# Transformer layers: differential, local and diffusion attention with a mixture of experts

A Trainium2 kernel in Tile, and a series of changes to it. Each change is traced through the code, then its result is given.

The kernel keeps eight sequences of 512 tokens by 256 features in the SBUF tile `x` and passes them through four stages: `diff`, `local`, `diffusion` and `experts`. Each stage opens its own pools; TensorE does products and transposes into PSUM, ScalarE the activations, VectorE and GpSimd the norms and elementwise work, and DMA queues move rows. Side work is written as generators that a `Between` object advances one step per call, so that norms, projections and feed-forward parts are emitted between the attention slots. In `local`, the tuple `slots` sets how many steps of `rotated` (r) and `gated` (g) run in each of eight slots per layer and sequence. Tile's dependency tracking orders reads and writes of the same bytes, and a tile's slot is reused only after all accesses of its earlier holder.

## The inputs

The reference program's inputs, by name, type and shape:

~~~text
L0_attn_X: float32 [8, 512, 256]
L0_attn_Wq: float32 [512, 256]
L0_attn_Wk: float32 [512, 256]
L0_attn_Wv: float32 [512, 256]
L0_attn_Wo: float32 [256, 512]
L0_attn_lq1: float32 [16, 16]
L0_attn_lk1: float32 [16, 16]
L0_attn_lq2: float32 [16, 16]
L0_attn_lk2: float32 [16, 16]
L0_attn_rms_scale: float32 [32]
L0_ffn_wqkv: float32 [2, 256, 1536]
L0_ffn_q_scale: float32 [2, 64]
L0_ffn_k_scale: float32 [2, 64]
L0_ffn_wo: float32 [2, 512, 256]
L0_ffn_ln_g: float32 [2, 256]
L0_ffn_ln_b: float32 [2, 256]
L0_ffn_w1: float32 [2, 256, 1364]
L0_ffn_b1: float32 [2, 1364]
L0_ffn_w2: float32 [2, 682, 256]
L0_ffn_b2: float32 [2, 256]
L1_attn_Wqk_t: float32 [256, 256]
L1_attn_Wv_t: float32 [256, 256]
L1_attn_Wo_t: float32 [256, 256]
L1_attn_tau_t: float32 [16, 1, 1]
L1_attn_Wqk_c: float32 [256, 256]
L1_attn_Wv_c: float32 [256, 256]
L1_attn_Wo_c: float32 [256, 256]
L1_attn_tau_c: float32 [8, 1, 1]
L1_attn_ln1_w: float32 [256]
L1_attn_ln1_b: float32 [256]
L1_attn_ln2_w: float32 [256]
L1_attn_ln2_b: float32 [256]
L1_attn_gamma1: float32 [256]
L1_attn_gamma2: float32 [256]
L1_ffn_gate_w: float32 [256, 8]
L1_ffn_w1: float32 [8, 256, 512]
L1_ffn_b1: float32 [8, 512]
L1_ffn_ln1_g: float32 [8, 512]
L1_ffn_ln1_b: float32 [8, 512]
L1_ffn_w2: float32 [8, 512, 256]
L1_ffn_b2: float32 [8, 256]
L1_ffn_ln_g: float32 [256]
L1_ffn_ln_b: float32 [256]
~~~

## The kernel

This version passes the check below. Parts that the changes do not touch are left out, as marked.

~~~python
from contextlib import ExitStack
import numpy as np
import concourse.bass as bass
import concourse.tile as tile
from concourse import mybir
from concourse._compat import with_exitstack
F32 = mybir.dt.float32
BF16 = mybir.dt.bfloat16
AF = mybir.ActivationFunctionType
ALU = mybir.AluOpType
AX = mybir.AxisListType
PSUM = bass.MemoryType.PSUM
P = 128
NB = 8
NT = 4
S = P * NT
D = 256
DC = D // P
EPS = 1e-5
NEG = -3.0e38
AH = 16
FH = 8
FL = 2
HID = int(D * 4 * 2 / 3)
HCH = [(m, min(P, HID - m)) for m in range(0, HID, P)]
TH = 16
CH = 8
NE = 8
EH = 2 * D
EC = EH // P
PARTS = 2
CAP = NB // PARTS * S
TILES = 2 * CAP // P + NE
ROWS = NE * CAP + NE * P
C_WIDTHS = dict(ID=P, G=P, MASK=5 * P, BLK=P, ONE=P, TIE=NE * NE, K16=1, SA=1, SB=1, EPS=1, K0=1, H0=1, H1=1, B32=P, TRI=P,
                CAP=NE, STEP=CAP // P, TILE=TILES)
C_N = sum(C_WIDTHS.values())
# ... lines 38 to 80 left out
class Between:
    def __init__(self):
        self.work = []
    def add(self, parts, first=False):
        self.work.insert(0 if first else len(self.work), parts)
    def __call__(self):
        if self.work and next(self.work[0], self) is self:
            self.work.pop(0)
    def end(self):
        while self.work:
            self()
class Net:
    def __init__(self, tc, a, out):
        self.tc, self.nc, self.a, self.out = tc, tc.nc, a, out
        self.flip = 0
    def begin(self, ctx):
        nc = self.nc
        keep = ctx.enter_context(self.tc.tile_pool(name="keep", bufs=1))
        self.const = keep.tile([P, C_N], F32, name="const", tag="const")
        nc.sync.dma_start(self.const, self.a["const"])
        self.ident = self.const[:, C_ID:C_ID + P]
        self.mhalf = keep.tile([P, 64], F32, name="mhalf", tag="mhalf")
        nc.gpsimd.memset(self.mhalf, -0.5)
        self.x = keep.tile([P, NB * NT, D], F32, name="x", tag="x")
        xin = self.a["L0_attn_X"].rearrange("b (t p) d -> p b t d", p=P)
        for b in range(NB):
            nc.sync.dma_start(self.x[:, b * NT:(b + 1) * NT, :], xin[:, b])
    def xb(self, b):
        return self.x[:, b * NT:(b + 1) * NT, :]
    def copy(self, out, in_):
        self.flip ^= 1
        if self.flip:
            self.nc.scalar.copy(out, in_)
        else:
            self.nc.vector.tensor_copy(out, in_)
    def power(self, out, in_, mul, add):
        nc = self.nc
        nc.gpsimd.tensor_scalar(out, in_, mul, add, ALU.mult, ALU.add)
        nc.gpsimd.tensor_tensor(out, out, self.mhalf[:, :out.shape[1]], ALU.pow)
    def norm(self, pool, srcs, outs):
        nc, n = self.nc, len(srcs)
        mv = pool.tile([P, n, 2], F32, name="mv", tag=f"mv{n}", bufs=3)
        st = pool.tile([P, n, 6], F32, name="st", tag=f"st{n}", bufs=3)
        for i, s in enumerate(srcs):
            nc.vector.bn_stats(st[:, i, :], s)
        for i in range(n):
            nc.vector.bn_aggr(mv[:, i, :], st[:, i, :])
        rs = pool.tile([P, n], F32, name="rs", tag=f"rs{n}", bufs=3)
        self.power(rs, mv[:, :, 1], 1.0, EPS)
        for i, (s, o) in enumerate(zip(srcs, outs)):
            nc.vector.tensor_scalar(o, s, mv[:, i, 0:1], rs[:, i:i + 1], ALU.subtract, ALU.mult)
    def norm_rows(self, pool, src, out):
        self.norm(pool, [src[:, t, :] for t in range(NT)], [out[:, t, :] for t in range(NT)])
    def turned(self, ps, src, dst, scale=None, bias=None):
        nc = self.nc
        for c in range(src.shape[2] // P):
            pt = ps.tile([P, S], F32, name="pt", tag="ps")
            for t in range(NT):
                nc.tensor.transpose(pt[:, t * P:(t + 1) * P], src[:, t, c * P:(c + 1) * P], self.ident)
            if scale is None:
                self.copy(dst[:, c, :], pt)
            else:
                nc.scalar.activation(dst[:, c, :], pt, AF.Identity, bias=bias[:, c:c + 1], scale=scale[:, c:c + 1])
    def mm(self, out, pairs):
        for i, (l, r) in enumerate(pairs):
            self.nc.tensor.matmul(out, lhsT=l, rhs=r, start=i == 0, stop=i == len(pairs) - 1)
    def project(self, ps, lhs, rhs, use, first=range(0, NT, 2)):
        for t0 in first:
            pp = ps.tile([P, 2, D], F32, name="pp", tag="ps")
# ... lines 150 to 152 left out
    def column(self, pool, src, n, tag):
        t = pool.tile([P, n], F32, name=tag, tag=tag)
        self.nc.sync.dma_start(t, src.rearrange("(c p) -> p c", p=P))
        return t
    def row(self, pool, src, n, tag):
        t = pool.tile([P, n], F32, name=tag, tag=tag)
        self.nc.sync.dma_start(t, src.partition_broadcast(P))
        return t
    def tok(self, t):
        return slice(t * P, (t + 1) * P)
    def load_diff(self, ctx):
        nc, a = self.nc, self.a
        w = ctx.enter_context(self.tc.tile_pool(name="wdiff", bufs=1))
        self.wq = w.tile([P, DC, 512], F32, name="wq", tag="wq")
        self.wk = w.tile([P, DC, 512], F32, name="wk", tag="wk")
        self.wv = w.tile([P, DC, 512], F32, name="wv", tag="wv")
        self.wo = w.tile([P, 4, D], F32, name="wo", tag="wo")
        for t, n in ((self.wv, "wvT"), (self.wq, "wqT"), (self.wk, "wkT"), (self.wo, "woT")):
            nc.sync.dma_start(t, a[n].rearrange("(c p) f -> p c f", p=P))
        rms = w.tile([P, 1], F32, name="rms", tag="rms")
        for g in range(4):
            nc.sync.dma_start(rms[32 * g:32 * g + 32, :], a["L0_attn_rms_scale"].unsqueeze(1))
        for c in range(4):
            nc.vector.tensor_scalar(self.wo[:, c, :], self.wo[:, c, :], rms, 1.0 - 0.8, ALU.mult, ALU.mult)
        lam = []
        for i in "12":
            q = w.tile([P, AH, 16], F32, name="lq" + i, tag="lq" + i)
            k = w.tile([P, AH, 16], F32, name="lk" + i, tag="lk" + i)
            nc.sync.dma_start(q, a["L0_attn_lq" + i].partition_broadcast(P))
            nc.sync.dma_start(k, a["L0_attn_lk" + i].partition_broadcast(P))
            nc.vector.tensor_mul(q, q, k)
            s = w.tile([P, AH], F32, name="ls" + i, tag="ls" + i)
            nc.vector.tensor_reduce(s, q, AX.X, ALU.add)
            nc.scalar.activation(s, s, AF.Exp)
            lam.append(s)
        nlam = w.tile([P, AH], F32, name="nlam", tag="nlam")
        nc.vector.tensor_sub(nlam, lam[1], lam[0])
        nc.vector.tensor_scalar_add(nlam, nlam, -0.8)
        self.nlam = w.tile([P, 4], F32, name="nlam4", tag="nlam4")
        for i in range(4):
            g = slice(32 * i, 32 * i + 32)
            nc.vector.tensor_copy(self.nlam[g, :], nlam.rearrange("p (q i) -> p q i", i=4)[g, :, i])
        self.spread = self.spreads(w)
    def spreads(self, pool):
        s = []
        for i in range(2):
            t = pool.tile([P, NT, 4, 32], F32, name=f"spread{i}", tag=f"spread{i}")
# ... lines 200 to 202 left out
    def maxima(self, ps, sp):
        pm = ps.tile([P, S], F32, name="pm", tag="ps")
# ... lines 205 to 207 left out
    def diff(self, nb):
        with ExitStack() as ctx:
            pool = lambda n, b, **k: ctx.enter_context(self.tc.tile_pool(name=n, bufs=b, **k))
# ... lines 211 to 215 left out
            ones = self.const[:, C_ONE:C_ONE + 32]
            own = self.const[:, C_MASK:C_MASK + P].unsqueeze(1).to_broadcast([P, 2, P])
            column = lambda c: self.const[:, c:c + 1]
            def rows(b):
                h = wk.tile([P, NT, D], F32, name="h", tag="h", bufs=1)
                self.norm_rows(small, self.xb(b), h)
                between.add(prepare(b, h))
            def prepare(b, h):
                hT = wk.tile([P, DC, S], F32, name="hT", tag="hT")
                self.turned(ps, h, hT)
                v = wk.tile([P, NT, AH, 32], F32, name="v", tag="v")
                seqs[b] = hT, v
                for t in range(NT):
                    yield
                    pv = ps.tile([P, AH, 32], F32, name="pv", tag="ps")
                    self.mm(pv.rearrange("p h e -> p (h e)"),
                            [(hT[:, c, self.tok(t)], self.wv[:, c, :]) for c in range(DC)])
                    nc.scalar.copy(v[:, t], pv)
            def queries(n):
                b, r = divmod(n // 2, 4)
                hT = seqs[b][0]
                pq = ps.tile([P, S], F32, name="pq", tag="ps")
                self.mm(pq, [(self.wq[:, c, self.tok(r)], hT[:, c, :]) for c in range(DC)])
                for i, c in enumerate((C_H0, C_H1)):
                    q = wk.tile([P, S], F32, name=f"qT{i}", tag=f"qT{i}")
                    nc.scalar.activation(q, pq, AF.Copy, scale=column(c))
                    qk[n + i] = [q]
            def keys(n):
                b, r = divmod(n // 2, 4)
                hT = seqs[b][0]
                pk = ps.tile([P, S], F32, name="pk", tag="ps")
                self.mm(pk, [(self.wk[:, c, self.tok(r)], hT[:, c, :]) for c in range(DC)])
                for i, (c, one) in enumerate(((C_H0, C_K16), (C_H1, C_K0))):
                    k = wk.tile([P, S], F32, name=f"kT{i}", tag=f"kT{i}")
                    nc.scalar.activation(k, pk, AF.Identity, bias=column(one), scale=column(c))
                    qk[n + i].append(k)
            def slot(m, e):
                if m is not None:
# ... lines 254 to 256 left out
                    sc = psm.tile([P, 2, S], F32, name="sc", tag="sc")
# ... lines 258 to 260 left out
                if e is not None:
                    n, k, h0 = e
                    qT, kT = qk[n]
                    if (n, k) not in es:
                        es[n, k] = wk.tile([P, 4, S - k * P], F32, name=f"e{k}", tag=f"e{k}")
                    x = es[n, k]
                    sa = pse.tile([P, 2, S], F32, name="sa", tag="sa")
# ... lines 268 to 279 left out
            def lower(n):
                qT = qk[n][0]
                nc.vector.tensor_add(qT, qT, self.maxima(ps, self.spread[n % 2]))
            def values(n, k):
                b, r = divmod(n // 2, 4)
                if k == 0:
                    pos[n] = ps.tile([P, S], F32, name="po", tag="ps")
# ... lines 287 to 293 left out
                if k == 2:
                    got[n] = wk.tile([P, S], F32, name=f"oc{n % 2}", tag=f"oc{n % 2}")
# ... lines 296 to 299 left out
            def divide(n):
                b, r = divmod(n // 2, 4)
                x = es.pop((n, 0))
                pn = ps.tile([P, S], F32, name="pn", tag="ps")
                for g in range(4):
                    nc.tensor.matmul(pn[group(g), :], lhsT=ones, rhs=x[:, g, :], start=True, stop=True)
                rec = wk.tile([P, S], F32, name="rec", tag="rec")
# ... lines 307 to 309 left out
                if n % 2:
                    oc = got.pop(n - 1)
                    nc.vector.tensor_add(oc, oc, got.pop(n))
                    sq = wk.tile([P, S], F32, name="sq", tag="sq", bufs=1)
                    nc.gpsimd.tensor_mul(sq, oc, oc)
                    between.add(heads(n // 2, oc, sq), first=True)
            def heads(m, oc, sq):
                b, r = divmod(m, 4)
                if r == 0:
                    outs[b] = wk.tile([P, 4, S], F32, name="oT", tag="oT")
                pr = ps.tile([P, S], F32, name="pr", tag="ps")
                self.mm(pr, [(self.const[:, C_B32:C_B32 + P], sq)])
                rs = wk.tile([P, S], F32, name="rs", tag="rs", bufs=1)
                nc.scalar.activation(rs, pr, AF.Ln, bias=column(C_EPS))
                nc.scalar.activation(rs, rs, AF.Exp, scale=-0.5)
                nc.gpsimd.tensor_mul(outs[b][:, r, :], oc, rs)
                if r == 3:
                    between.add(finish(b))
                return
                yield
            def finish(b):
                oT = outs.pop(b)
                for t in range(NT):
                    if t:
                        yield
                    pp = ps.tile([P, D], F32, name="pp", tag="ps")
                    self.mm(pp, [(oT[:, c, self.tok(t)], self.wo[:, c, :]) for c in range(4)])
                    z = wk.tile([P, D], F32, name="z", tag="z")
                    self.norm(small, [pp], [z])
                    xs = self.xb(b)[:, t, :]
                    nc.gpsimd.tensor_add(xs, xs, z)
            between = Between()
            nc.scalar.preload_act_table_set("natural_log_exp_and_others")
            total = 8 * nb
            rows(0)
            between.end()
# ... lines 346 to 348 left out
            def unit(s, o, tiles):
                n, j = divmod(s, 8)
                return (n, tiles[j // 2], o ^ 2 * (j % 2)) if 0 <= n < total else None
            order = ((2, (0,)), (3, (1, 3)), (4, (2,)))
            for s in range(8 * (total + 3)):
# ... lines 354 to 375 left out
    def load_projections(self, w, l):
        nc, a = self.nc, self.a
        g = {}
        g["qkv"] = w.tile([P, DC, 1536], F32, name=f"qkv{l}", tag="qkv")
        nc.sync.dma_start(g["qkv"], a["L0_ffn_wqkv"][l].rearrange("(c p) f -> p c f", p=P))
        g["rot"] = w.tile([P, 4, NT, 64], F32, name=f"rot{l}", tag="rot")
        nc.sync.dma_start(g["rot"].rearrange("p k t e -> p (k t e)"), a["rotary"])
        for k, n in ((0, "L0_ffn_q_scale"), (1, "L0_ffn_k_scale")):
            s = w.tile([P, 2, 64], F32, name=f"s{l}{k}", tag=f"s{k}")
            nc.sync.dma_start(s[:, 0, :], a[n][l].partition_broadcast(P))
            for i in range(2):
                nc.sync.dma_start(s[:, 1, 32 * i:32 * i + 32], a[n][l][32 - 32 * i:64 - 32 * i].partition_broadcast(P))
            for i in range(2):
                t = g["rot"][:, 2 * i + k]
                nc.gpsimd.tensor_mul(t, t, s[:, i, :].unsqueeze(1).to_broadcast([P, NT, 64]))
        return g
    def load_local(self, w, l):
        nc, a = self.nc, self.a
        g = {}
        g["wo"] = w.tile([P, 4, D], F32, name=f"lwo{l}", tag="wo")
        nc.sync.dma_start(g["wo"], a["L0_ffn_wo"][l].rearrange("(c p) f -> p c f", p=P))
        g["w1"] = w.tile([P, DC, 2 * HID], F32, name=f"lw1{l}", tag="w1")
        nc.sync.dma_start(g["w1"], a["L0_ffn_w1"][l].rearrange("(c p) f -> p c f", p=P))
        n, full = len(HCH), HID // P
        g["w2"] = w.tile([P, n, D], F32, name=f"lw2{l}", tag="w2")
        nc.sync.dma_start(g["w2"][:, :full, :], a["L0_ffn_w2"][l][:full * P].rearrange("(c p) f -> p c f", p=P))
        nc.sync.dma_start(g["w2"][:HID - full * P, full, :], a["L0_ffn_w2"][l][full * P:])
        g["b1"] = w.tile([P, 2, n], F32, name=f"lb1{l}", tag="b1")
        for i in range(2):
            b1 = a["L0_ffn_b1"][l][i * HID:(i + 1) * HID]
            with nc.allow_non_contiguous_dma(reason="a bias"):
                nc.sync.dma_start(g["b1"][:, i, :full], b1[:full * P].rearrange("(c p) -> p c", p=P))
                nc.sync.dma_start(g["b1"][:HID - full * P, i, full:], b1[full * P:].unsqueeze(1))
        with nc.allow_non_contiguous_dma(reason="a scale"):
            g["g"] = self.column(w, a["L0_ffn_ln_g"][l], DC, "lg")
            g["b"] = self.column(w, a["L0_ffn_ln_b"][l], DC, "lb")
        g["b2"] = self.row(w, a["L0_ffn_b2"][l], D, "lb2")
        return g
    def local(self, nb, early, first):
        with ExitStack() as ctx:
            pool = lambda n, b, **k: ctx.enter_context(self.tc.tile_pool(name=n, bufs=b, **k))
# ... lines 417 to 419 left out
            nc = self.nc
            proj, rest = {0: first}, {0: self.load_local(w, 0)}
            saved = [dram.tile([P, NT, D], F32, name=f"saved{b}", tag=f"saved{b}") for b in range(nb)]
            combos = [(l, b) for l in range(FL) for b in range(nb)]
            qkv, weights, sums, attended = {}, {}, {}, {}
            two = lambda name: big.tile([P, 2, S], F32, name=name, tag="big")
            def begin(b):
                nc.sync.dma_start(saved[b], self.xb(b))
                self.norm_rows(small, self.xb(b), self.xb(b))
            def flipped(src, dsts, scale=None, bias=None):
                pt = two("lpt")
                for c in range(DC):
                    for t in range(NT):
                        nc.tensor.transpose(pt[:, c, self.tok(t)], src[:, t, self.tok(c)], self.ident)
                for c, dst in enumerate(dsts):
                    if scale is None:
                        self.copy(dst, pt[:, c, :])
                    else:
                        nc.scalar.activation(dst, pt[:, c, :], AF.Identity, bias=bias[:, c:c + 1], scale=scale[:, c:c + 1])
            def rotated(c):
                l, b = combos[c]
                if l not in proj:
                    proj[l] = self.load_projections(early, l)
                g, y = proj[l], self.xb(b)
                hT = wk.tile([P, DC, S + 1], F32, name="lhT", tag="hT")
                nc.gpsimd.memset(hT[:, 1, 0:1], 0.0)
                flipped(y, (hT[:, 0, 0:S], hT[:, 1, 1:S + 1]))
                qT = wk.tile([P, 4, S], F32, name="lqT", tag="qT")
                kT = wk.tile([P, 4, S], F32, name="lkT", tag="kT")
                v = wk.tile([P, NT, 512], F32, name="lv", tag="lv")
                qkv[c] = qT, kT, v
                rows = {}
                def heads(t):
                    pp = two("lqk")
                    for i in range(2):
                        self.mm(pp[:, i, :], [(hT[:, c, self.tok(t)], g["qkv"][:, c, i * 512:(i + 1) * 512]) for c in range(DC)])
                    pp = pp.rearrange("p i (h e) -> p i h e", e=64)
                    sq = wk.tile([P, 2, FH, 64], F32, name="lsq", tag="lsq")
                    nc.scalar.activation(sq, pp, AF.Square)
                    ss = small.tile([P, 2, FH], F32, name="ss", tag="ss")
                    nc.vector.tensor_reduce(ss, sq, AX.X, ALU.add)
                    sf = ss.rearrange("p i h -> p (i h)")
                    nc.vector.tensor_scalar_max(sf, sf, 1e-24)
                    nc.gpsimd.tensor_tensor(sf, sf, self.mhalf[:, :2 * FH], ALU.pow)
                    cos, sin = (g["rot"][:, 2 * k:2 * k + 2, t, :].unsqueeze(2) for k in range(2))
                    over = wk.tile([P, 2, FH, 64], F32, name="over", tag="lsq")
                    for lo, hi in ((0, 32), (32, 0)):
                        nc.vector.tensor_mul(over[:, :, :, lo:lo + 32], pp[:, :, :, hi:hi + 32],
                                             sin[:, :, :, lo:lo + 32].to_broadcast([P, 2, FH, 32]))
                    qk = wk.tile([P, 2, FH, 64], F32, name="qk", tag="qk")
                    nc.vector.tensor_mul(qk, pp, cos.to_broadcast([P, 2, FH, 64]))
                    nc.gpsimd.tensor_add(qk, qk, over)
                    nc.gpsimd.tensor_mul(qk, qk, ss.unsqueeze(3).to_broadcast([P, 2, FH, 64]))
                    rows[t] = qk
                def turn(t):
                    pt = two("lpt")
                    x = rows.pop(t).rearrange("p i h e -> p (i h e)")
                    for i in range(8):
                        nc.tensor.transpose(pt[:, i // 4, self.tok(i % 4)], x[:, self.tok(i)], self.ident)
                    for i, dst in enumerate((qT, kT)):
                        self.copy(dst[:, :, self.tok(t)], pt[:, i, :].rearrange("p (c q) -> p c q", q=P))
                def values(t0):
                    pv = two("lpv")
                    for i in range(2):
                        self.mm(pv[:, i, :], [(hT[:, c, self.tok(t0 + i)], g["qkv"][:, c, 1024:]) for c in range(DC)])
                    nc.scalar.copy(v[:, t0:t0 + 2, :], pv)
                for f, t in ((heads, 0), (heads, 1), (values, 0), (turn, 0), (heads, 2), (turn, 1),
                             (heads, 3), (values, 2), (turn, 2), (turn, 3)):
                    yield
                    f(t)
            def scores(c, u):
# ... lines 491 to 499 left out
                p = wk.tile([P, 2, S], F32, name="lp", tag="lp")
                c1 = C_MASK + (P if j else 0)
                nc.vector.tensor_add(p[:, :, :n], sc[:, :, :n], self.const[:, c1:c1 + n].unsqueeze(1).to_broadcast([P, 2, n]))
                nm = small.tile([P, 2, 2], F32, name="lnm", tag="lnm")
                if j:
                    nc.vector.tensor_reduce(nm, p.rearrange("p i (w k) -> p i w k", k=2 * P), AX.X, ALU.max, negate=True)
                else:
                    nc.vector.tensor_reduce(nm[:, :, 0], p[:, :, 0:P], AX.X, ALU.max, negate=True)
                    nc.vector.tensor_reduce(nm[:, :, 1], p[:, :, P:n], AX.X, ALU.max, negate=True)
                rs = small.tile([P, 2, 2], F32, name="lrs", tag="lrs")
                for i in range(2):
                    for k, (c0, t, k0, m) in enumerate(parts):
                        x = p[:, i, c0:c0 + m * P]
                        nc.scalar.activation(x, x, AF.Exp, bias=nm[:, i, k:k + 1], accum_out=rs[:, i, k:k + 1])
                nc.vector.reciprocal(rs, rs)
                if j:
                    x = p.rearrange("p i (w k) -> p i w k", k=2 * P)
                    nc.gpsimd.tensor_mul(x, x, rs.unsqueeze(3).to_broadcast([P, 2, 2, 2 * P]))
                else:
                    for k, (c0, t, k0, m) in enumerate(parts):
                        x = p[:, :, c0:c0 + m * P]
                        nc.gpsimd.tensor_mul(x, x, rs[:, :, k].unsqueeze(2).to_broadcast([P, 2, m * P]))
                weights[c, u] = p
            def turned(c, u):
                p = weights.pop((c, u))
                h, j = divmod(u, 2)
                if j == 0:
                    sums[c, h] = wk.tile([P, 2, 896], F32, name="lpT", tag="lpT")
                n = 384 if j == 0 else 512
                pt = two("lpt")
                for i in range(2):
                    for k in range(n // P):
                        nc.tensor.transpose(pt[:, i, self.tok(k)], p[:, i, self.tok(k)], self.ident)
                self.copy(sums[c, h][:, :, 384 * j:384 * j + n], pt[:, :, :n])
            def attend(c, h):
                v = qkv[c][2]
                if h == 0:
                    attended[c] = wk.tile([P, 4, S], F32, name="loT", tag="loT", bufs=1)
                pT = sums.pop((c, h))
                po = two("lpo")
                for t in range(NT):
                    for k in range(max(t - 1, 0), t + 1):
                        for i in range(2):
                            nc.tensor.matmul(po[64 * i:64 * i + 64, 0, self.tok(t)], lhsT=v[:, k, (2 * h + i) * 64:(2 * h + i) * 64 + 64],
                                             rhs=pT[:, i, self.tok(t + k)], start=k == max(t - 1, 0), stop=k == t)
                nc.scalar.copy(attended[c][:, h, :], po[:, 0, :])
            def gated(c):
                l, b = combos[c]
                if l not in rest:
                    rest[l] = self.load_local(w, l)
                g, y = rest[l], self.xb(b)
                oT = attended.pop(c)
                pp = two("lpp").rearrange("p i (t d) -> p (i t) d", d=D)
                for t in range(NT):
                    self.mm(pp[:, t, :], [(oT[:, i, self.tok(t)], g["wo"][:, i, :]) for i in range(4)])
                nc.vector.tensor_add(y, y, pp)
                hs = wk.tile([P, NT, D], F32, name="hs", tag="hs", bufs=1)
                nc.gpsimd.memset(hs[0:1, 0, P:D], 0.0)
                nc.scalar.dma_start(hs[1:P, :, P:D], y[0:P - 1, :, P:D])
                nc.scalar.dma_start(hs[0:1, 1:NT, P:D], y[P - 1:P, 0:NT - 1, P:D])
                nc.gpsimd.tensor_copy(hs[:, :, 0:P], y[:, :, 0:P])
                self.norm_rows(small, hs, hs)
                nc.gpsimd.tensor_add(y, y, g["b2"].unsqueeze(1).to_broadcast([P, NT, D]))
                yield
                hT = wk.tile([P, DC, S + 1], F32, name="ghT", tag="hT")
                flipped(hs, (hT[:, 0, 0:S], hT[:, 1, 0:S]), g["g"], g["b"])
                u = wk.tile([P, len(HCH), S], F32, name="u", tag="u", bufs=1)
                yield
                for m, (m0, n) in enumerate(HCH):
                    pa = two("lpa")
                    for i in (1, 0):
                        self.mm(pa[:n, i, :], [(g["w1"][:, c, i * HID + m0:i * HID + m0 + n], hT[:, c, 0:S]) for c in range(DC)])
                    gl = wk.tile([P, S], F32, name="gl", tag="gl")
                    nc.scalar.activation(gl[:n, :], pa[:n, 1, :], AF.Gelu, bias=g["b1"][:n, 1, m:m + 1])
                    nc.vector.scalar_tensor_tensor(u[:n, m, :], pa[:n, 0, :], g["b1"][:n, 0, m:m + 1], gl[:n, :], ALU.add, ALU.mult)
                    if m % 3 == 2:
                        yield
                for t0 in range(0, NT, 2):
                    if t0:
                        yield
                    pp = two("lpp").rearrange("p i (t d) -> p (i t) d", d=D)
                    for t in range(2):
                        self.mm(pp[:, t, :], [(u[:n, m, self.tok(t0 + t)], g["w2"][:n, m, :]) for m, (_, n) in enumerate(HCH)])
                    nc.vector.tensor_add(y[:, t0:t0 + 2, :], y[:, t0:t0 + 2, :], pp[:, 0:2, :])
                if l == FL - 1:
                    xs = wk.tile([P, NT, D], F32, name="lx", tag="hs", bufs=1)
                    nc.sync.dma_start(xs, saved[b])
                    self.norm_rows(small, y, y)
                    nc.gpsimd.tensor_add(y, y, xs)
            first, second = Between(), Between()
            r, g = first, second
            total = len(combos)
            for b in range(min(2, nb)):
                begin(b)
            r.add(rotated(0))
            r.end()
            slots = ((g, r), (g, r), (g,), (r, r, r), (g, r, r), (g,), (r, r, r), (g, r))
            for c in range(total + 1):
                if c + 1 < total:
                    r.add(rotated(c + 1))
                for u, calls in enumerate(slots):
                    if c < total:
                        scores(c, u)
                    if u == 2 and c:
                        g.add(gated(c - 1))
                    half = (len(calls) + 1) // 2
                    for f in calls[:half]:
                        f()
                    before = (c, u - 1) if u else (c - 1, 7)
                    if before in weights:
                        turned(*before)
                    for f in calls[half:]:
                        f()
                    if before[1] % 2 and (before[0], before[1] // 2) in sums:
                        attend(before[0], before[1] // 2)
                    if u == 5 and c + 2 < nb:
                        begin(c + 2)
                qkv.pop(c - 1, None)
            r.end()
            g.end()
    def load_diffusion(self, ctx):
        nc, a = self.nc, self.a
        w = ctx.enter_context(self.tc.tile_pool(name="wdiffusion", bufs=1))
        g = self.dw = {}
        for k, n, f in (("qk", "wqktT", 512), ("v", "L1_attn_Wv_t", D), ("o", "L1_attn_Wo_t", D), ("cqk", "L1_attn_Wqk_c", D),
                        ("cv", "wvcT", D), ("co", "L1_attn_Wo_c", D)):
            g[k] = w.tile([P, DC, f], F32, name="dw" + k, tag="dw" + k)
# ... lines 627 to 630 left out
        with nc.allow_non_contiguous_dma(reason="scales"):
# ... lines 632 to 634 left out
            tau = w.tile([P, 4], F32, name="tau", tag="tau")
# ... lines 636 to 638 left out
            g["ct"] = w.tile([P, DC], F32, name="ctau", tag="ctau")
# ... lines 640 to 643 left out
        for k, c in (("sa", C_SA), ("sb", C_SB)):
            g[k] = w.tile([P, 4], F32, name="d" + k, tag="d" + k)
# ... lines 646 to 648 left out
        for i in range(2):
            t = w.tile([P, NT, TH, 32], F32, name=f"tv{i}", tag=f"tv{i}")
# ... lines 651 to 653 left out
    def diffusion(self, nb):
        with ExitStack() as ctx:
            pool = lambda n, b, **k: ctx.enter_context(self.tc.tile_pool(name=n, bufs=b, **k))
# ... lines 657 to 661 left out
            def prepare(b):
                y = wk.tile([P, NT, D], F32, name="ty", tag="ty", bufs=3)
                self.norm_rows(small, self.xb(b), y)
                h = wk.tile([P, NT, D], F32, name="th", tag="th", bufs=1)
                self.norm_rows(small, y, h)
                yield
                hT = wk.tile([P, DC, S], F32, name="thT", tag="thT")
# ... lines 669 to 676 left out
            def queries(n):
                b, r = divmod(n, 4)
                hT = state[b][1]
                pp = ps.tile([P, S], F32, name="tqk", tag="ps")
                self.mm(pp, [(g["qk"][:, c, self.tok(r)], hT[:, c, :]) for c in range(DC)])
                kT = wk.tile([P, S], F32, name="tkT", tag="tkT", bufs=3)
                nc.scalar.activation(kT, pp, AF.Identity, bias=self.const[:, C_K16:C_K16 + 1])
                sq = wk.tile([P, S], F32, name="tsq", tag="tsq", bufs=1)
                nc.gpsimd.tensor_mul(sq, kT, kT)
                qT = wk.tile([P, S], F32, name="tqT", tag="tqT", bufs=3)
                nc.gpsimd.tensor_scalar(qT, kT, g["sa"][:, r:r + 1], g["sb"][:, r:r + 1], ALU.mult, ALU.add)
                qk[n] = qT, kT, sq
            def squares(n):
                qT, kT, sq = qk[n]
                pq = ps.tile([P, S], F32, name="tq2", tag="ps")
                self.mm(pq, [(self.const[:, C_G:C_G + P], sq)])
                nc.vector.tensor_add(kT, kT, pq)
            def lower(n):
                qT = qk[n][0]
                nc.vector.tensor_add(qT, qT, self.maxima(ps, self.spread[n % 2]))
            def slot(m, e):
                if m is not None:
                    n, t, g0 = m
                    qT, kT, _ = qk[n]
                    sc = big.tile([P, 2, S], F32, name="tsc", tag="big")
# ... lines 702 to 704 left out
                if e is not None:
                    n, k, h0 = e
                    qT, kT, _ = qk[n]
                    if (n, k) not in es:
                        es[n, k] = wk.tile([P, 4, S], F32, name="te", tag="te", bufs=4)
                    sa = big.tile([P, 2, S], F32, name="tsa", tag="big")
# ... lines 711 to 719 left out
            def sums(n, k):
                b, r = divmod(n, 4)
                if k == 0:
                    pos[n] = ps.tile([P, S], F32, name="tpo", tag="ps")
# ... lines 724 to 727 left out
                if k == NT - 1:
                    oc = wk.tile([P, S], F32, name="toc", tag="toc")
                    nc.scalar.copy(oc, pos.pop(n))
                    outs[n] = oc
            def divide(n):
                b, r = divmod(n, 4)
                if r == 0:
                    outs["o", b] = wk.tile([P, NT, TH, 16], F32, name="to", tag="to")
                oc = outs.pop(n)
                pt = ps.tile([P, NT, 4, 32], F32, name="tpt", tag="ps")
                for t in range(NT):
                    nc.tensor.transpose(pt[:, t].rearrange("p h e -> p (h e)"), oc[:, self.tok(t)], self.ident)
                rec = small.tile([P, NT, 4], F32, name="trec", tag="trec")
# ... lines 741 to 743 left out
            def finish(b):
                y = state.pop(b)[0]
                o = outs.pop(("o", b))
                oT = wk.tile([P, DC, S], F32, name="toT", tag="toT", bufs=1)
                self.turned(ps, o.rearrange("p t h e -> p t (h e)"), oT)
                yield
                def add(t0, pp):
                    nc.vector.tensor_add(y[:, t0:t0 + 2, :], y[:, t0:t0 + 2, :], pp)
                for t0 in range(0, NT, 2):
                    self.project(ps, lambda t: [oT[:, c, self.tok(t)] for c in range(DC)], [g["o"][:, c, :] for c in range(DC)], add, [t0])
                    yield
                h = wk.tile([P, NT, D], F32, name="th", tag="th", bufs=1)
                self.norm_rows(small, y, h)
                yield
                hT = wk.tile([P, DC, S], F32, name="chT", tag="chT", bufs=1)
                self.turned(ps, h, hT, g["g2"], g["b2"])
                yield
                qk = wk.tile([P, NT, D], F32, name="cqk", tag="cqk", bufs=1)
# ... lines 762 to 765 left out
                pd = ps.tile([P, DC, P], F32, name="cpd", tag="ps")
                for i in range(DC):
                    self.mm(pd[:, i, :], [(qk[:, t, self.tok(i)], qk[:, t, self.tok(i)]) for t in range(NT)])
                dot = small.tile([P, DC, P], F32, name="dot", tag="dot", bufs=1)
                nc.vector.tensor_copy(dot, pd)
                dg = small.tile([P, DC, P], F32, name="dg", tag="dg", bufs=1)
                nc.gpsimd.tensor_mul(dg, dot, self.ident.unsqueeze(1).to_broadcast([P, DC, P]))
                yield
                pr = ps.tile([P, DC, P], F32, name="cpr", tag="ps")
# ... lines 775 to 779 left out
                nm = small.tile([P, DC], F32, name="cnm", tag="cnm")
                nc.vector.tensor_reduce(nm, dot, AX.X, ALU.max, negate=True)
                rs = small.tile([P, DC], F32, name="crs", tag="crs")
# ... lines 783 to 787 left out
                pw = ps.tile([P, DC, D], F32, name="cpw", tag="ps")
                for i in range(DC):
                    self.mm(pw[:, i, :], [(dot[:, i, :], g["co"][:, i, :])])
                wc = wk.tile([P, DC, D], F32, name="wc", tag="wc", bufs=1)
                self.copy(wc, pw)
                yield
                pv = ps.tile([P, DC, D], F32, name="cpv", tag="ps")
                for i in range(DC):
                    self.mm(pv[:, i, :], [(g["cv"][:, c, self.tok(i)], wc[:, c, :]) for c in range(DC)])
                wv = wk.tile([P, DC, D], F32, name="wvc", tag="wvc", bufs=1)
# ... lines 798 to 832 left out
    def scratch(self, ctx):
        nc = self.nc
        dram = ctx.enter_context(self.tc.tile_pool(name="rows", bufs=1, space=bass.MemoryType.DRAM))
        self.rows = [[dram.tile([ROWS, D], F32, name=f"{n}rows{i}", tag=f"{n}rows{i}") for n in "xy"] for i in range(PARTS)]
    def clear_rows(self, ctx):
        nc = self.nc
        w = ctx.enter_context(self.tc.tile_pool(name="zero", bufs=1))
        z = w.tile([P, 4 * D], F32, name="zero", tag="zero")
        nc.gpsimd.memset(z, 0.0)
        for x in sum(self.rows, []):
            for r in range(0, ROWS, 4 * P):
                nc.sync.dma_start(x[r:r + 4 * P].rearrange("(p r) d -> p (r d)", r=4), z)
    def load_experts(self, ctx):
        nc, a = self.nc, self.a
        w = ctx.enter_context(self.tc.tile_pool(name="wexp", bufs=1))
        g = self.ew = {}
        g["gate"] = w.tile([P, DC, NE], F32, name="gate", tag="gate")
        nc.sync.dma_start(g["gate"], a["L1_ffn_gate_w"].rearrange("(c p) f -> p c f", p=P))
        g["w1"] = w.tile([P, NE, DC, EH], F32, name="ew1", tag="ew1")
        g["w2"] = w.tile([P, NE, EC, D], F32, name="ew2", tag="ew2")
        g["b"] = w.tile([P, NE, EH + D], F32, name="ebias", tag="ebias")
        g["n"] = w.tile([P, NE, 2, EC], F32, name="enorm", tag="enorm")
# ... lines 855 to 865 left out
    def experts(self, nb):
        with ExitStack() as ctx:
            pool = lambda n, b, **k: ctx.enter_context(self.tc.tile_pool(name=n, bufs=b, **k))
# ... lines 869 to 879 left out
            def row(c, n):
                return self.const[:, c:c + n]
            def gate(b):
                part = b // per
                xf = wk.tile([P, NT, D], F32, name="xf", tag="xf", bufs=NB)
                self.norm_rows(small, self.xb(b), xf)
                yield
                xT = wk.tile([P, DC, S], F32, name="xT", tag="xz")
                self.turned(ps, xf, xT)
                yield
                pg = ps.tile([P, NT, NE], F32, name="pg", tag="ps")
                for t in range(NT):
                    self.mm(pg[:, t, :], [(xT[:, c, self.tok(t)], g["gate"][:, c, :]) for c in range(DC)])
                nm = small.tile([P, NT], F32, name="enm", tag="enm")
                nc.vector.tensor_reduce(nm, pg, AX.X, ALU.max, negate=True)
                p = small.tile([P, NT, NE], F32, name="ep", tag="ep")
# ... lines 896 to 899 left out
                ahead = small.tile([P, NT, NE, NE], F32, name="ahead", tag="ahead", bufs=1)
                same = small.tile([P, NT, NE, NE], F32, name="same", tag="same", bufs=1)
# ... lines 902 to 905 left out
                rank = small.tile([P, NT, NE], F32, name="rank", tag="rank")
                nc.vector.tensor_reduce(rank, ahead, AX.X, ALU.add)
                yield
                sel = small.tile([P, NT, NE], F32, name="sel", tag="sel")
                nc.vector.tensor_scalar(sel, rank, 1.5, None, ALU.is_lt)
                run = small.tile([P, NT + 1, NE], F32, name="run", tag="run")
# ... lines 912 to 918 left out
                pp = ps.tile([P, NT, NE], F32, name="ppos", tag="ps")
                flat = lambda x: x.rearrange("p t e -> p (t e)")
                self.mm(flat(pp), [(row(C_TRI, P), flat(sel)), (row(C_ONE, P), flat(run[:, 0:NT, :]))])
                pos = small.tile([P, NT, NE], F32, name="pos", tag="pos")
                nc.vector.tensor_add(pos, pp, row(C_CAP, NE).unsqueeze(1).to_broadcast([P, NT, NE]))
                two = small.tile([P, 2, 2, NT, NE], F32, name="two", tag="two", bufs=2)
# ... lines 925 to 927 left out
                val = small.tile([P, 2, 2, NT], F32, name="val", tag="val", bufs=NB)
                nc.vector.tensor_reduce(val, two, AX.X, ALU.add)
                slots = small.tile([P, 2 * NT], mybir.dt.int32, name="slots", tag="slots", bufs=NB)
                nc.vector.tensor_copy(slots, val[:, 0].rearrange("p k t -> p (k t)"))
                den = small.tile([P, NT], F32, name="den", tag="den")
# ... lines 933 to 947 left out
            def table(part, run):
                pc = ps.tile([P, NE], F32, name="pcount", tag="ps")
                self.mm(pc, [(row(C_ONE, P), run[:, NT, :])])
                n = small.tile([P, NE], F32, name="count", tag="count", bufs=1)
                nc.vector.tensor_copy(n, pc)
                thr = row(C_STEP, CAP // P)
                over = small.tile([P, NE, CAP // P], F32, name="over", tag="eover", bufs=1)
                nc.vector.tensor_tensor(over, n.unsqueeze(2).to_broadcast([P, NE, CAP // P]),
                                        thr.unsqueeze(1).to_broadcast([P, NE, CAP // P]), ALU.is_gt)
                nt = small.tile([P, NE], F32, name="ntiles", tag="ntiles", bufs=1)
                nc.vector.tensor_reduce(nt, over, AX.X, ALU.add)
                m = small.tile([P, NE, NE], F32, name="upto", tag="upto", bufs=1)
                nc.vector.tensor_mul(m, tie, nt.unsqueeze(1).to_broadcast([P, NE, NE]))
                end = small.tile([P, NE], F32, name="end", tag="end", bufs=1)
                nc.vector.tensor_reduce(end, m, AX.X, ALU.add)
                nc.vector.tensor_add(end, end, nt)
                ge = small.tile([P, 2, TILES, NE], F32, name="past", tag="past", bufs=1)
# ... lines 965 to 968 left out
                es = small.tile([P, 2, TILES], F32, name="estart", tag="estart", bufs=1)
                nc.vector.tensor_reduce(es, ge, AX.X, ALU.add)
                f = small.tile([P, 4, TILES], F32, name="offsets", tag="offsets", bufs=1)
# ... lines 972 to 976 left out
                tables[part] = small.tile([P, 4, TILES], mybir.dt.int32, name="table", tag="table", bufs=2)
                nc.vector.tensor_copy(tables[part], f)
            def value(part, i, k, engine, top):
                return nc.values_load(tables[part][0:1, k, i:i + 1], engines=[engine], min_val=0, max_val=top,
                                      skip_runtime_bounds_check_because="the table's expert and row are bounded as they are made")
            def load(part, i):
                x = wk.tile([P, D], F32, name="ex", tag="ex", bufs=4)
# ... lines 984 to 986 left out
            def hidden(part, i, x):
                pt = pst.tile([P, DC, P], F32, name="ext", tag="pst")
                for c in range(DC):
                    nc.tensor.transpose(pt[:, c, :], x[:, self.tok(c)], self.ident)
                xT = wk.tile([P, DC, P], F32, name="exT", tag="exT")
# ... lines 992 to 994 left out
                ph = psh.tile([P, EH], F32, name="ph", tag="psh")
                self.mm(ph, [(xT[:, c, :], w1[:, bass.ds(e + c * EH, EH)]) for c in range(DC)])
                h = wk.tile([P, EH], F32, name="eh", tag="eh", bufs=3)
# ... lines 998 to 1000 left out
            def outer(part, i, r, h, e, eb):
                pt = pst.tile([P, EC, P], F32, name="eht", tag="pst")
# ... lines 1003 to 1005 left out
                hT = wk.tile([P, EC, P], F32, name="ehT", tag="ehT")
# ... lines 1007 to 1009 left out
                py = psy.tile([P, D], F32, name="py", tag="psy")
                self.mm(py, [(hT[:, c, :], w2[:, bass.ds(e + c * D, D)]) for c in range(EC)])
                y = wk.tile([P, D], F32, name="ey", tag="ey", bufs=3)
# ... lines 1013 to 1016 left out
            def finish(b):
                xf, slots, w = routes.pop(b)
                y = self.rows[b // per][1]
                got = []
                for k in range(2):
                    t2 = wk.tile([P, NT, D], F32, name="egot", tag="egot", bufs=2)
                    for t in range(NT):
                        nc.gpsimd.indirect_dma_start(t2[:, t, :], None, y[:, :],
                                                     bass.IndirectOffsetOnAxis(ap=slots[:, k * NT + t:k * NT + t + 1], axis=0))
                    got.append(t2)
                    yield
                for k in range(2):
                    for t in range(NT):
                        nc.vector.scalar_tensor_tensor(xf[:, t, :], got[k][:, t, :], w[:, k, t:t + 1], xf[:, t, :], ALU.mult, ALU.add)
                yield
                z = wk.tile([P, NT, D], F32, name="ez", tag="xz")
                self.norm_rows(small, xf, z)
                nc.gpsimd.tensor_mul(z, z, g["lg"].unsqueeze(1).to_broadcast([P, NT, D]))
                nc.gpsimd.tensor_add(z, z, g["lb"].unsqueeze(1).to_broadcast([P, NT, D]))
                yield
                self.norm_rows(small, z, z)
                nc.gpsimd.tensor_add(z, z, self.xb(b))
                nc.sync.dma_start(xout[:, b], z)
# ... lines 1040 to 1065 left out
def network(ctx: ExitStack, tc: tile.TileContext, a, out, nb=NB, parts=(1, 2, 3, 4)):
    net = Net(tc, a, out)
    net.begin(ctx)
    if 4 in parts:
        net.scratch(ctx)
    with ExitStack() as local:
        early = local.enter_context(tc.tile_pool(name="early", bufs=1))
        with ExitStack() as w:
            if 1 in parts:
                net.load_diff(w)
            if 4 in parts:
                net.clear_rows(w)
            if 2 in parts:
                first = net.load_projections(early, 0)
            if 1 in parts:
                net.diff(nb)
        if 2 in parts:
            net.local(nb, early, first)
    with ExitStack() as w:
        if 3 in parts:
            net.load_diffusion(w)
            net.diffusion(nb)
    with ExitStack() as w:
        if 4 in parts:
            net.load_experts(w)
            net.experts(nb)
    if 4 not in parts:
        for b in range(nb):
# ... lines 1094 to 1111 left out
def kernel(**inputs):
# ... lines 1113 to 1116 left out
    for name, v in arrange(inputs).items():
        arrays[f"in_{name}_dram"] = v
        args[name] = nc.dram_tensor(f"in_{name}_dram", v.shape, mybir.dt.from_np(v.dtype), kind="ExternalInput").ap()
    out = nc.dram_tensor("out_0_dram", (NB, S, D), F32, kind="ExternalOutput").ap()
# ... lines 1121 to 1125 left out
~~~

## The check

Each version is built for the chip and then run in the instruction-level simulator with its race detector on. The run must end, and the outputs must be finite and agree with the reference within bounds. A version can fail by a data race (a PSUM bank conflict among them), a semaphore race, a deadlock, NaN or inf, wrong values, a read of memory that it has not written, or a refusal by the build. The simulator fills memory that was never written with NaN and refuses most reads of bytes that still belong to an earlier tile. Tile gives a tile its slot at its first write; tiles of one tag take their slots in the order in which the code first writes them, while other ready work may be reordered; a deadlock over slots is found when the kernel is built.

## Change 1, to the kernel above

~~~diff
--- before.py
+++ after.py
@@ -102,9 +102,11 @@
         self.mhalf = keep.tile([P, 64], F32, name="mhalf", tag="mhalf")
         nc.gpsimd.memset(self.mhalf, -0.5)
         self.x = keep.tile([P, NB * NT, D], F32, name="x", tag="x")
+        self.load_rows(range(1))
+    def load_rows(self, seqs):
         xin = self.a["L0_attn_X"].rearrange("b (t p) d -> p b t d", p=P)
-        for b in range(NB):
-            nc.sync.dma_start(self.x[:, b * NT:(b + 1) * NT, :], xin[:, b])
+        for b in seqs:
+            self.nc.sync.dma_start(self.xb(b), xin[:, b])
     def xb(self, b):
         return self.x[:, b * NT:(b + 1) * NT, :]
     def copy(self, out, in_):
@@ -417,14 +419,15 @@
             w = pool("wlocal", 1)
             wk, small = pool("l_wk", 2), pool("l_small", 4)
             big, dram = pool("l_big", 4, space=PSUM), pool("l_x", 1, space=bass.MemoryType.DRAM)
-            nc = self.nc
+            nc, tc = self.nc, self.tc
             proj, rest = {0: first}, {0: self.load_local(w, 0)}
             saved = [dram.tile([P, NT, D], F32, name=f"saved{b}", tag=f"saved{b}") for b in range(nb)]
             combos = [(l, b) for l in range(FL) for b in range(nb)]
-            qkv, weights, sums, attended = {}, {}, {}, {}
+            qkv, weights, sums, attended, last = {}, {}, {}, {}, {}
             two = lambda name: big.tile([P, 2, S], F32, name=name, tag="big")
+            def save(b):
+                nc.sync.dma_start(saved[b], self.xb(b))
             def begin(b):
-                nc.sync.dma_start(saved[b], self.xb(b))
                 self.norm_rows(small, self.xb(b), self.xb(b))
             def flipped(src, dsts, scale=None, bias=None):
                 pt = two("lpt")
@@ -511,14 +514,14 @@
                     for k, (c0, t, k0, m) in enumerate(parts):
                         x = p[:, i, c0:c0 + m * P]
                         nc.scalar.activation(x, x, AF.Exp, bias=nm[:, i, k:k + 1], accum_out=rs[:, i, k:k + 1])
-                nc.vector.reciprocal(rs, rs)
+                last[0] = nc.vector.reciprocal(rs, rs).ins
                 if j:
                     x = p.rearrange("p i (w k) -> p i w k", k=2 * P)
-                    nc.gpsimd.tensor_mul(x, x, rs.unsqueeze(3).to_broadcast([P, 2, 2, 2 * P]))
+                    last[1] = nc.gpsimd.tensor_mul(x, x, rs.unsqueeze(3).to_broadcast([P, 2, 2, 2 * P])).ins
                 else:
                     for k, (c0, t, k0, m) in enumerate(parts):
                         x = p[:, :, c0:c0 + m * P]
-                        nc.gpsimd.tensor_mul(x, x, rs[:, :, k].unsqueeze(2).to_broadcast([P, 2, m * P]))
+                        last[1] = nc.gpsimd.tensor_mul(x, x, rs[:, :, k].unsqueeze(2).to_broadcast([P, 2, m * P])).ins
                 weights[c, u] = p
             def turned(c, u):
                 p = weights.pop((c, u))
@@ -555,16 +558,17 @@
                 nc.vector.tensor_add(y, y, pp)
                 hs = wk.tile([P, NT, D], F32, name="hs", tag="hs", bufs=1)
                 nc.gpsimd.memset(hs[0:1, 0, P:D], 0.0)
-                nc.scalar.dma_start(hs[1:P, :, P:D], y[0:P - 1, :, P:D])
-                nc.scalar.dma_start(hs[0:1, 1:NT, P:D], y[P - 1:P, 0:NT - 1, P:D])
+                nc.sync.dma_start(hs[1:P, :, P:D], y[0:P - 1, :, P:D])
+                nc.sync.dma_start(hs[0:1, 1:NT, P:D], y[P - 1:P, 0:NT - 1, P:D])
                 nc.gpsimd.tensor_copy(hs[:, :, 0:P], y[:, :, 0:P])
-                self.norm_rows(small, hs, hs)
-                nc.gpsimd.tensor_add(y, y, g["b2"].unsqueeze(1).to_broadcast([P, NT, D]))
+                yield
+                with tc.issue_after(last[0]), tc.issue_after(last[1]):
+                    self.norm_rows(small, hs, hs)
+                    nc.gpsimd.tensor_add(y, y, g["b2"].unsqueeze(1).to_broadcast([P, NT, D]))
                 yield
                 hT = wk.tile([P, DC, S + 1], F32, name="ghT", tag="hT")
                 flipped(hs, (hT[:, 0, 0:S], hT[:, 1, 0:S]), g["g"], g["b"])
                 u = wk.tile([P, len(HCH), S], F32, name="u", tag="u", bufs=1)
-                yield
                 for m, (m0, n) in enumerate(HCH):
                     pa = two("lpa")
                     for i in (1, 0):
@@ -590,10 +594,12 @@
             r, g = first, second
             total = len(combos)
             for b in range(min(2, nb)):
+                save(b)
+            for b in range(min(2, nb)):
                 begin(b)
             r.add(rotated(0))
             r.end()
-            slots = ((g, r), (g, r), (g,), (r, r, r), (g, r, r), (g,), (r, r, r), (g, r))
+            slots = ((g, r), (g, r), (g,), (r, r, r), (r, r, g), (g,), (r, r, r), (g, r))
             for c in range(total + 1):
                 if c + 1 < total:
                     r.add(rotated(c + 1))
@@ -612,8 +618,8 @@
                         f()
                     if before[1] % 2 and (before[0], before[1] // 2) in sums:
                         attend(before[0], before[1] // 2)
-                    if u == 5 and c + 2 < nb:
-                        begin(c + 2)
+                    if u in (2, 6) and c + 2 < nb:
+                        save(c + 2) if u == 2 else begin(c + 2)
                 qkv.pop(c - 1, None)
             r.end()
             g.end()
@@ -1073,10 +1079,11 @@
         with ExitStack() as w:
             if 1 in parts:
                 net.load_diff(w)
+            net.load_rows(range(1, NB))
+            if 2 in parts:
+                first = net.load_projections(early, 0)
             if 4 in parts:
                 net.clear_rows(w)
-            if 2 in parts:
-                first = net.load_projections(early, 0)
             if 1 in parts:
                 net.diff(nb)
         if 2 in parts:
~~~

The change splits the row loads and the save from begin, reorders slots, moves the hs copies to the sync queue, and ties gated's norm to last. Two things are to be checked: whether save(b) copies xb(b) into saved[b] before begin(b) normalises it in place, and whether the issue_after edges to last[0] and last[1] form no cycle with slot releases.

`save(b)` for sequences 0 and 1 has its own loop ahead of the `begin(b)` loop. For the other six, `save(c + 2) if u == 2 else begin(c + 2)` runs with c = 0 to 5: the copy at u = 2, the norm at u = 6. Meanwhile `gated(c - 1)` writes a different sequence. The norm overwrites bytes that the DMA reads, so it waits for that DMA; `rotated(c + 2)` is added only in iteration c + 1. `saved[b]` holds the unnormalised rows.

`gated` has five yields, so six steps, and `slots` holds six g calls from u = 2 to the next u = 1. Step 1 reads `loT` at u = 2, ahead of `attend(c, 0)`. The norm is step 2, at u = 4, behind `scores(c, 4)`, or in the last iteration, which has no scores, behind `scores(c - 1, 7)`.

Both edges therefore point to earlier instructions. In `scores(c, 4)`, `p` needs the slot that `turned(c, 2)` finished reading at u = 3, and `nm` and `rs` are read only inside `scores`. Every `big` tile is emptied in the step that fills it. Nothing that `last` waits for, directly or through a slot, waits for `gated`'s norm, so no circle forms.

Verdict: it passes the check.

Result: the version passed the check.

## Change 2, on top of change 1

This one passes the check and is taken as given; a later change starts from it.

~~~diff
--- before.py
+++ after.py
@@ -102,11 +102,9 @@
         self.mhalf = keep.tile([P, 64], F32, name="mhalf", tag="mhalf")
         nc.gpsimd.memset(self.mhalf, -0.5)
         self.x = keep.tile([P, NB * NT, D], F32, name="x", tag="x")
-        self.load_rows(range(1))
-    def load_rows(self, seqs):
         xin = self.a["L0_attn_X"].rearrange("b (t p) d -> p b t d", p=P)
-        for b in seqs:
-            self.nc.sync.dma_start(self.xb(b), xin[:, b])
+        for b in range(NB):
+            nc.sync.dma_start(self.x[:, b * NT:(b + 1) * NT, :], xin[:, b])
     def xb(self, b):
         return self.x[:, b * NT:(b + 1) * NT, :]
     def copy(self, out, in_):
@@ -1079,11 +1077,10 @@
         with ExitStack() as w:
             if 1 in parts:
                 net.load_diff(w)
-            net.load_rows(range(1, NB))
+            if 4 in parts:
+                net.clear_rows(w)
             if 2 in parts:
                 first = net.load_projections(early, 0)
-            if 4 in parts:
-                net.clear_rows(w)
             if 1 in parts:
                 net.diff(nb)
         if 2 in parts:
~~~

## Change 3, on top of change 2

~~~diff
--- before.py
+++ after.py
@@ -519,7 +519,7 @@
                 else:
                     for k, (c0, t, k0, m) in enumerate(parts):
                         x = p[:, :, c0:c0 + m * P]
-                        last[1] = nc.gpsimd.tensor_mul(x, x, rs[:, :, k].unsqueeze(2).to_broadcast([P, 2, m * P])).ins
+                        nc.gpsimd.tensor_mul(x, x, rs[:, :, k].unsqueeze(2).to_broadcast([P, 2, m * P]))
                 weights[c, u] = p
             def turned(c, u):
                 p = weights.pop((c, u))
@@ -556,17 +556,16 @@
                 nc.vector.tensor_add(y, y, pp)
                 hs = wk.tile([P, NT, D], F32, name="hs", tag="hs", bufs=1)
                 nc.gpsimd.memset(hs[0:1, 0, P:D], 0.0)
-                nc.sync.dma_start(hs[1:P, :, P:D], y[0:P - 1, :, P:D])
-                nc.sync.dma_start(hs[0:1, 1:NT, P:D], y[P - 1:P, 0:NT - 1, P:D])
+                nc.scalar.dma_start(hs[1:P, :, P:D], y[0:P - 1, :, P:D])
+                nc.scalar.dma_start(hs[0:1, 1:NT, P:D], y[P - 1:P, 0:NT - 1, P:D])
                 nc.gpsimd.tensor_copy(hs[:, :, 0:P], y[:, :, 0:P])
-                yield
-                with tc.issue_after(last[0]), tc.issue_after(last[1]):
-                    self.norm_rows(small, hs, hs)
-                    nc.gpsimd.tensor_add(y, y, g["b2"].unsqueeze(1).to_broadcast([P, NT, D]))
+                self.norm_rows(small, hs, hs)
+                nc.gpsimd.tensor_add(y, y, g["b2"].unsqueeze(1).to_broadcast([P, NT, D]))
                 yield
                 hT = wk.tile([P, DC, S + 1], F32, name="ghT", tag="hT")
                 flipped(hs, (hT[:, 0, 0:S], hT[:, 1, 0:S]), g["g"], g["b"])
                 u = wk.tile([P, len(HCH), S], F32, name="u", tag="u", bufs=1)
+                yield
                 for m, (m0, n) in enumerate(HCH):
                     pa = two("lpa")
                     for i in (1, 0):
~~~

The change drops the issue_after block, returns the hs copies to the scalar queue, and moves a yield in gated back behind the allocation of u. Two things are to be checked: whether norm_rows on hs and the b2 add into y are ordered after both DMAs, and whether gated ends within its g calls before hs, u and loT are reused.

Four instructions fill `hs`: the memset of partition 0, tile 0; the DMA into `hs[1:P, :, P:D]`; the DMA into `hs[0:1, 1:NT, P:D]`; and the copy into `hs[:, :, 0:P]`. Together they cover all 128 by 4 by 256 elements. `self.norm_rows(small, hs, hs)` reads those bytes, so its `bn_stats` waits for both DMA semaphores, whichever queue issued them. The `g["b2"]` add writes `y`, which both DMAs read, so it waits for them too. `last` is still assigned, but nothing reads it.

`gated` now yields after the b2 add, after `u` is allocated, at m = 2 and m = 5 of the six chunks of HID = 682, and at t0 = 2. Five yields make six steps. `slots` gives six g calls, at u = 2, 4, 5, 7 and then 0 and 1, so step 6 ends the generator before the next `gated` is added at u = 2.

`hs` and `u` have one buffer each. In the last layer `lx` takes the slot of `hs` in step 6, after `flipped` has read `hs` in step 2, and the first writes of the next `gated` follow that end. `loT` is read in step 1, emitted at u = 2 ahead of `attend(c, 0)`, which writes the next one.

Verdict: it passes the check.

Result: the version passed the check.

## Change 4, to the kernel above

~~~diff
--- before.py
+++ after.py
@@ -329,14 +329,15 @@
                 yield
             def finish(b):
                 oT = outs.pop(b)
-                for t in range(NT):
-                    if t:
-                        yield
-                    pp = ps.tile([P, D], F32, name="pp", tag="ps")
-                    self.mm(pp, [(oT[:, c, self.tok(t)], self.wo[:, c, :]) for c in range(4)])
-                    z = wk.tile([P, D], F32, name="z", tag="z")
-                    self.norm(small, [pp], [z])
-                    xs = self.xb(b)[:, t, :]
+                for t0 in range(0, NT, 2):
+                    pp = ps.tile([P, 2, D], F32, name="pp", tag="ps")
+                    for t in range(2):
+                        if t0 + t:
+                            yield
+                        self.mm(pp[:, t, :], [(oT[:, c, self.tok(t0 + t)], self.wo[:, c, :]) for c in range(4)])
+                    z = wk.tile([P, 2, D], F32, name="z", tag="z")
+                    self.norm(small, [pp[:, t, :] for t in range(2)], [z[:, t, :] for t in range(2)])
+                    xs = self.xb(b)[:, t0:t0 + 2, :]
                     nc.gpsimd.tensor_add(xs, xs, z)
             between = Between()
             nc.scalar.preload_act_table_set("natural_log_exp_and_others")
~~~

The change makes finish in diff handle two token tiles per pp and z, with a yield between the two products and one norm for both. Two things are to be checked: whether the larger z and the new norm tiles fit in SBUF beside the other pools, and whether a pp held across a yield leaves ps slots for the tiles written meanwhile.

`z` grows from 1,024 to 2,048 bytes per partition. The norm's tiles become `mv2`, `st2` and `rs2` with three buffers; padded to 32 bytes, only `st` grows, from 32 to 64. The printed tiles of `keep`, `early`, `wdiff` and `zero` come to 85,536 bytes. Those of `wk`, two deep, came to 120,832; a third buffer would add 56,320, beyond what the passing kernel could hold. With the norm tiles the new sum of the printed tiles is 209,280 bytes, under the about 208 KiB that the Trainium skill's SBUF page leaves usable.

`pp` is 2 * 256 * 4 = 2,048 bytes, one bank. The second product's `start` clears written-bits of that bank but no data, and the first group is already complete.

Across the yield `pp` keeps one `ps` slot. Its first product has read from all four slices of `oT`, each of which `heads` wrote whole, so the second needs nothing further. The norm tiles and `z` pass only between instructions of `finish`. A later `ps` tile may wait for `pp`, but this ready work can go ahead of it, so the slot comes free.

Verdict: it passes the check.

Result: the version passed the check.

## Change 5, on top of change 1

~~~diff
--- before.py
+++ after.py
@@ -599,7 +599,7 @@
                 begin(b)
             r.add(rotated(0))
             r.end()
-            slots = ((g, r), (g, r), (g,), (r, r, r), (r, r, g), (g,), (r, r, r), (g, r))
+            slots = ((g, r), (g, r), (g,), (r, r, r), (g, r, r), (g,), (r, r, r), (g, r))
             for c in range(total + 1):
                 if c + 1 < total:
                     r.add(rotated(c + 1))
@@ -618,8 +618,8 @@
                         f()
                     if before[1] % 2 and (before[0], before[1] // 2) in sums:
                         attend(before[0], before[1] // 2)
-                    if u in (2, 6) and c + 2 < nb:
-                        save(c + 2) if u == 2 else begin(c + 2)
+                    if u == 5 and c + 2 < nb:
+                        begin(c + 2)
                 qkv.pop(c - 1, None)
             r.end()
             g.end()
@@ -1079,11 +1079,10 @@
         with ExitStack() as w:
             if 1 in parts:
                 net.load_diff(w)
-            net.load_rows(range(1, NB))
+            if 4 in parts:
+                net.clear_rows(w)
             if 2 in parts:
                 first = net.load_projections(early, 0)
-            if 4 in parts:
-                net.clear_rows(w)
             if 1 in parts:
                 net.diff(nb)
         if 2 in parts:
~~~

The change restores the earlier slots order, replaces the later save and begin calls by begin at u == 5, and replaces the second load_rows call with clear_rows in network. Two things are to be checked: whether saved[b] is written for every b that gated reads back, and whether every sequence of self.x is loaded before rows reads it.

`begin` inside `local` holds only the norm since the copy moved into `save`. After this diff `save(b)` is called only in `for b in range(min(2, nb)):`, for b = 0 and 1; the call at u == 5 is `begin(c + 2)` alone. `gated` with `l == FL - 1` runs `nc.sync.dma_start(xs, saved[b])` for all eight sequences, so six of those DRAM tiles are read without ever being written. That is a fault, but `local` comes after `diff`.

`Net.begin` calls `self.load_rows(range(1))`, which loads sequence 0 only. The call for `range(1, NB)` is gone from `network`, and `clear_rows` in its place writes `self.rows`, not `x`. So `x` holds 4 of its 32 tiles when `net.diff(nb)` starts.

`diff` covers total = 8 * 8 values of n, and `queries(n)` takes `seqs[b]` for b up to 7, which only `rows(b)` leads to, through `prepare`. `rows(1)` calls `self.norm_rows(small, self.xb(1), h)`, whose `bn_stats` reads SBUF bytes of `x` that nothing wrote. This read comes ahead of every read of `saved[b]`, which `gated` makes in its last layer only, so it is met first.

Verdict: it reads memory that it has not written, or goes out of bounds.

Result: the version read memory that it had not written, or went out of bounds.

~~~text
RuntimeError: Attempt to read data for sbuf tensor x_62 (id: 8) accessed memory that's uninitialized
~~~
